# A change to a kernel

A Trainium2 kernel in raw Bass. Each change is traced through the code before it is run; then its result is given, and at the end why.

## The inputs

From the reference program:

~~~python
kernel_name = 'mk_vit_tower_d2_tok_img1024_r4_d17c4e'
~~~

The reference program's inputs, by name, type and shape:

~~~text
x: float32 [16, 3, 96, 96]
L0_tok_W: float32 [256, 768]
L0_tok_b: float32 [256]
L0_tok_cls_token: float32 [1, 1, 256]
L0_tok_pos_embed: float32 [1, 37, 256]
L0_attn_W_kv: float32 [256, 64]
L0_attn_g_kv: float32 [64]
L0_attn_W_kdec: float32 [64, 256]
L0_attn_W_vdec: float32 [64, 256]
L0_attn_W_q: float32 [256, 128]
L0_attn_W_qdec: float32 [128, 256]
L0_attn_W_krope: float32 [256, 512]
L0_attn_W_qrope: float32 [128, 512]
L0_attn_W_o: float32 [256, 256]
L0_ffn_shared_up: float32 [1, 256, 1024]
L0_ffn_shared_down: float32 [1, 1024, 256]
L0_ffn_routed_up: float32 [8, 256, 1024]
L0_ffn_routed_down: float32 [8, 1024, 256]
L0_ffn_router_w: float32 [256, 8]
L1_attn_w_in: float32 [256, 256]
L1_attn_w_x: float32 [256, 96]
L1_attn_w_dt: float32 [64, 256]
L1_attn_b_dt: float32 [256]
L1_attn_A_log: float32 [256, 16]
L1_attn_Dp: float32 [256]
L1_ffn_gate_weight: float32 [64, 256]
L1_ffn_e_bias: float32 [64]
L1_ffn_w1: float32 [64, 128, 256]
L1_ffn_w2: float32 [64, 256, 128]
L1_ffn_w3: float32 [64, 128, 256]
L1_ffn_shared_gate: float32 [256, 256]
L1_ffn_shared_up: float32 [256, 256]
L1_ffn_shared_down: float32 [256, 256]
~~~

## The kernel

This version passes the check below. Parts that the changes do not touch are left out, as marked.

~~~python
from contextlib import ExitStack
import numpy as np
import concourse.bass as bass
from concourse import mybir
F32 = mybir.dt.float32
BF16 = mybir.dt.bfloat16
ALU = mybir.AluOpType
ACT = mybir.ActivationFunctionType
AX = mybir.AxisListType
P = 128
B = 16
T = 37
NT = B * T
# ... lines 14 to 21 left out
NH, HD, RD = 16, 16, 32
R_KV, R_Q = 64, 128
SCALE = float(HD + RD) ** -0.5
IMGS = 3
GR = IMGS * T
GROUPS = [(g * GR, min(GR, NT - g * GR)) for g in range(-(-NT // GR))]
NG = len(GROUPS)
MASKED = -1e30
PROBS = 4
SCR_ROPE = 16 * NT + NG * NH * 32 + 2 * NT + 2 * NT + 4 * P
# ... lines 32 to 73 left out
def vit_tower(nc, A, out):
    ctx = ExitStack()
    with ctx:
        def sb(name, shape, dt=F32):
            return ctx.enter_context(nc.sbuf_tensor(name, shape, dt))
        def sem(name):
            return ctx.enter_context(nc.semaphore(name))
        PS = ctx.enter_context(nc.psum_tensor("PS", [P, 8, 512], F32))
# ... lines 82 to 89 left out
        ident = sb("ident", [P, P])
# ... lines 91 to 93 left out
        maskb = sb("maskb", [GR, 4, GR], BF16)
        before = sb("before", [P, 8, 8])
# ... lines 96 to 139 left out
        (qk, vpad, OT, kvn, qc, wkac, rt) = views(
            (P, (2, 4, 2, NT)), (GR, (NG, NH, 32)), (P, (2, NT)), (R_KV, (NT,)), (P, (NT,)), (R_KV, (4, P)),
            (P, (2, 4, NT)))
        rope_at = SCR_ROPE
        prob = scratch[0:GR, rope_at:rope_at + PROBS * 8 * GR].rearrange("p (b h n) -> p b h n", b=PROBS, h=8)
        probT = scratch[0:GR, rope_at + PROBS * 8 * GR:rope_at + (PROBS + 4) * 8 * GR].rearrange("p (b h n) -> p b h n", b=4, h=8)
        assert rope_at + (PROBS + 4) * 8 * GR <= SCR
# ... lines 147 to 157 left out
        mx = sb("mx", [GR, NH])
        rsum = sb("rsum", [GR, 2, NH])
# ... lines 160 to 205 left out
            (32 + NS, (NT,)), (NS, (NT,)), (NS, (NT,)), (96, (NT,)),
            (P, (BA, NT)), (P, (STATES, 2, NT)), (P, (RING, NT)), (P, (2, NT)), (P, (CROWS, NT)))
        rows_c = nc.dram_tensor("rows_c", (NS, NT), F32, kind="Internal").ap()
        inp3 = sb("inp3", [96, NT], BF16)
        a_neg = sb("a_neg", [P, 2, NS])
        zerosb = sb("zerosb", [P, 512], BF16)
        w1s = sb("w1s", [P, SLOTS1, W1C])
        (silu_g, hT1, posm1, xe1, xeT1, ysp, hTs, sgs, acc_sb) = views(
            (P, (2, FIRST)), (P, (SLOTS1, NT)), (P, (NTILE, NR1 + 1)), (P, (2, 2, XGW)), (P, (2, 2 * MC)), (P, (2, D)),
            (P, (2, MC)), (P, (2, MC)), (P, (2, NTILE, D)))
        wsp = w0dn[:, :, :, :].rearrange("p s f d -> p (s f d)")[:, 0:GROUP * W1C].rearrange("p (q w) -> p q w", q=GROUP)
        oh = sb("oh", [P, 2, NTILE, MC], BF16)
        iota1 = sb("iota1", [P, TS])
        negslot = sb("negslot", [P, 1])
        tokens = sb("tokens", [P, NTILE + 1, 3], BF16)
        found = sb("found", [P, 2])
        idx_nxt = sb("idx_nxt", [P, 2], mybir.dt.uint32)
        idx_cur = sb("idx_cur", [P, 2, 2], mybir.dt.uint32)
        gate_cur = sb("gate_cur", [P, 2])
        xg = nc.dram_tensor("xg", (XROWS, XGW), F32, kind="Internal").ap()
        acc = [nc.dram_tensor(f"acc{q}", (XROWS, D), F32, kind="Internal").ap() for q in range(2)]
        scores = sb("scores", [P, NTILE, NR1])
        sfc = sb("sfc", [P, NTILE, NR1])
# ... lines 229 to 234 stand in the diff
        gates1 = sb("gates1", [P, NTILE, NR1 + 2])
        validb = sb("validb", [P, NTILE], BF16)
        early_b = sb("early_b", [P, NTILE, 3], BF16)
        upto = sb("upto", [NR1, NR1])
        place = sb("place", [NR1, NS1])
        numbers = sb("numbers", [NR1, 3])
        kept = sb("kept", [NR1, 1])
        dense = sb("dense", [NR1, 3])
        active = sb("active", [NR1, 4])
        rank_n = sb("rank_n", [NR1, 4])
        onehot = sb("onehot", [NR1, NLIST])
        sums_f = sb("sums_f", [1, 6])
        loops_f = sb("loops_f", [1, 4])
        counts = sb("counts", [1, 2])
        lists = sb("lists", [1, LM_AT + 1], mybir.dt.int32)
        patch_in = [sem(f"patch_in{k}") for k in range(KP)]
        pos_in = sem("pos_in")
        attn_in = sem("attn_in")
        attn2_in = sem("attn2_in")
        route_in = sem("route_in")
        scan_in = sem("scan_in")
        embed_mm = sem("embed_mm")
        dve_step = sem("dve_step")
        act_step = sem("act_step")
        var_ready = sem("var_ready")
        std_ready = sem("std_ready")
        shift_ready, xn_ready, xn_act = sem("shift_ready"), sem("xn_ready"), sem("xn_act")
        xT_mm = sem("xT_mm")
        xT_lo = sem("xT_lo")
        xT_hi = sem("xT_hi")
        sq_rms_ready, rrms_qc_ready, kvrow_kvn_ready = (
            sem(n) for n in ("sq_rms_ready", "rrms_qc_ready", "kvrow_kvn_ready"))
        kvq_mm = sem("kvq_mm")
        rope_mm, rope_read, rope_done = sem("rope_mm"), sem("rope_read"), sem("rope_done")
# ... lines 269 to 275 stand in the diff
        route0_mm, route0_step, r0_exp = sem("route0_mm"), sem("route0_step"), sem("r0_exp")
        up_in = [sem(f"up_in{s}") for s in range(SLOTS0 + 1)]
        dn_in = [sem(f"dn_in{s}") for s in range(SLOTS0 + 1)]
        dve_zeroed = sem("dve_zeroed")
        tail_ready = sem("tail_ready")
        items_ready, slots_ready, sorted_out = sem("items_ready"), sem("slots_ready"), sem("sorted_out")
        xe_in = [sem(f"xe_in{s}") for s in range(SLOTS0)]
        y_out = [sem(f"y_out{s}") for s in range(SLOTS0)]
        yg_in = [[sem(f"yg_in{k}_{t}") for t in range(NTILE)] for k in range(K0)]
        pool_passed = sem("pool_passed")
        xeT_mm, xeT_ready = sem("xeT_mm"), sem("xeT_ready")
        yT_ready, yback_mm = sem("yT_ready"), sem("yback_mm")
        up_mm, gelu_done, y_mm, y_taken = sem("up_mm"), sem("gelu_done"), sem("y_mm"), sem("y_taken")
        late_mm = sem("late_mm")
        u_mm = sem("u_mm")
        dtw_mm, dtw_ready = sem("dtw_mm"), sem("dtw_ready")
        bc_mm, b_c_ready = sem("bc_mm"), sem("b_c_ready")
        inp_part, inp_rest = sem("inp_part"), sem("inp_rest")
        rows_out, cb_in = sem("rows_out"), [sem(f"cb_in{q}") for q in range(2)]
        sp_taken_max = sem("sp_taken_max")
        dt_mm, sp_abs, sp_ln = sem("dt_mm"), sem("sp_abs"), sem("sp_ln")
        spexp_ready = sem("spexp_ready")
        dt_ready, dtu_ready, a_exp, a_ring_ready = sem("dt_ready"), sem("dtu_ready"), sem("a_exp"), sem("a_ring_ready")
        g_mm, inp_ready, du_ready = sem("g_mm"), sem("inp_ready"), sem("du_ready")
# ... lines 300 to 326 left out
        YT_PARTS = ((0, 3 * P), (3 * P, NT - 3 * P))
# ... lines 328 to 370 left out
        def _(sp):
# ... lines 372 to 376 left out
            sp.dma_start(ident[:, :], A["ident"]).then_inc(pos_in, 16)
# ... lines 378 to 400 left out
            for s, (a, b) in ((0, (0, part)), (1, (part, part + 3 * P)), (1, (part + 3 * P, 2 * part))):
                sp.dma_start(rows_by_expert[a:b].rearrange("(p r) d -> p r d", p=P),
                             zeros[:, :].unsqueeze(1).broadcast_to([P, (b - a) // P, D])).then_inc(y_out[s], 16)
# ... lines 404 to 435 left out
            sp.dma_start(xg[NT:XROWS, :].rearrange("(p r) d -> p (r d)", r=2).rearrange("p (q w) -> p q w", w=2 * XGW // 4),
                         zeros[0:(XROWS - NT) // 2, 0:2 * XGW // 4].unsqueeze(1).broadcast_to(
# ... lines 438 to 441 left out
            sp.dma_start(cb[:, 0:2, :], rows_c[0:2, :].unsqueeze(0).broadcast_to([P, 2, NT])).then_inc(cb_in[0], 16)
            for n in range(2, NS):
# ... lines 444 to 447 left out
                sp.dma_start(cb[:, n % CROWS, :], rows_c[n].unsqueeze(0).broadcast_to([P, NT])).then_inc(cb_in[n % 2], 16)
# ... lines 449 to 471 left out
            sp.dma_start(xg[4 * P:NT, D:XGW], gates1[0:ROWS[4], 4, :]).then_inc(xg_in, 16)
            def load_experts(i, at, items):
                for s in range(SLOTS1):
                    x = i * 2 + (4 + s)
                    e = load_up(bass.ds(at(i, s), 1), x, s)
                    if items:
                        for q in range(2):
                            load_sparse(i, 2 * s + q)
                    load_down(e, x, s)
            with sp.Fori(0, short) as i:
                load_experts(i, lambda i, s: i * 2 + (HE + s), True)
            with sp.Fori(short, wide) as i:
                load_experts(i, lambda i, s: (i - short) * 2 + (FE + 2 + s), True)
            with sp.Fori(wide, both) as i:
                load_experts(i, lambda i, s: (i - wide) * 2 + (ME + s), True)
            load_experts(both, lambda i, s: mids * 2 + (ME + s), False)
            for q in range(2):
                sp.wait_ge(acc_done[q], both * 32 + 16 * ZEROED)
                sp.dma_start(acc_sb[:, q, 0:4, :], acc[q][0:4 * P, :].rearrange("(p t) d -> p t d", t=4)).then_inc(acc_in[q], 16)
                sp.dma_start(acc_sb[0:ROWS[4], q, 4, :], acc[q][4 * P:NT, :]).then_inc(acc_in[q], 16)
            for t in (4, 0, 2):
                store_rows(sp, t, both)
            sp.wait_ge(out_done, 16 * NTILE)
# ... lines 495 to 500 stand in the diff
            return rt_c if k % 3 == 2 else rt[:, k % 3]
        @block.gpsimd
        def _(pool):
            nc.gpsimd.memset(vpad[:, :, :, :], 0.0).then_inc(pool_zeroed, 1)
            nc.gpsimd.memset(zeros[:, :], 0.0).then_inc(pool_zeroed, 1)
            for k in range(7):
                u, odd = divmod(k, 2)
                m, r = 2 * (u // 2) + odd, rope_buffer(k)
# ... lines 509 to 521 stand in the diff
                for j in range(2):
                    nc.gpsimd.indirect_dma_start(
                        xe[:, s, j * D:(j + 1) * D], None, xrow,
                        bass.IndirectOffsetOnAxis(ap=idx0[:, s, j:j + 1], axis=0)).then_inc(xe_in[s], 16)
            for s in range(SLOTS0):
                pool.wait_ge(y_out[s], ROWS_ZEROED[s])
            pool.wait_ge(items_ready, 2)
            iters0 = pool.value_load(items[0:1, ITERS_AT:ITERS_AT + 1], min_val=2, max_val=PAIRS0 + 1)
            pool.wait_ge(tail_ready, 1)
            before_last = [pool.value_load(items[0:1, BEFORE_LAST + s:BEFORE_LAST + s + 1], min_val=0,
                                           max_val=PAIRS0) for s in range(SLOTS0)]
            pool.wait_ge(xe_in[0], 32)
            pool.wait_ge(up_in[0], 16)
            for t in range(NTILE):
                for k in range(K0):
                    nc.gpsimd.indirect_dma_start(
                        rows_by_expert, bass.IndirectOffsetOnAxis(ap=slots[0:ROWS[t], k, t:t + 1], axis=0),
                        xn[0:ROWS[t], t, :], None).then_inc(sorted_out, 16)
            pool.wait_ge(sorted_out, 16 * NTILE * K0)
            with pool.Fori(0, iters0) as i:
                for s in range(SLOTS0):
                    pool.wait_ge(xeT_mm, i * SLOTS0 + (s + 1))
                    pool.dma_start(xe[:, s, :].rearrange("p (j d) -> p j d", j=2),
                                   by_expert[i * SLOTS0 + (SLOTS0 + s)].rearrange("j p d -> p j d")).then_inc(xe_in[s], 16)
# ... lines 546 to 562 left out
            for q in range(2):
                for z in range(ZEROED):
                    pool.dma_start(acc[q][3 * P * z:3 * P * (z + 1), :].rearrange("(p r) d -> p r d", r=3),
                                   zeros[:, :].unsqueeze(1).broadcast_to([P, 3, D])).then_inc(acc_done[q], 16)
# ... lines 567 to 613 left out
        def _(act):
            steps = [0]
            def link(ins):
                steps[0] += 1
                ins.then_inc(act_step, 1)
                act.wait_ge(act_step, steps[0])
            def layernorm(l):
# ... lines 621 to 630 left out
                nc.scalar.copy(xT[:, 1, a * P:b * P], PS[:, XT_BANK[l] + 1, 0:(b - a) * P]).then_inc(xT_hi, 1)
            layernorm(0)
            for t in range(NTILE):
                act.wait_ge(kvq_mm, t + 1)
                nc.scalar.activation(kvsq[:, t, :], PS[:, KV_BANK[t], 0:R_KV], ACT.Square,
                                     accum_out=ssq[:, t:t + 1]).then_inc(sq_rms_ready, 1)
            act.wait_ge(sq_rms_ready, NTILE)
            nc.scalar.activation(rms[:, :], ssq[:, :], ACT.Sqrt, bias=RMS_EPS, scale=1.0 / R_KV).then_inc(sq_rms_ready, 1)
            act.wait_ge(rrms_qc_ready, 1)
            for t in range(NTILE):
                nc.scalar.activation(kvrow[:, t, :], PS[:, KV_BANK[t], 0:R_KV], ACT.Copy,
                                     scale=rrms[:, t:t + 1]).then_inc(kvrow_kvn_ready, 1)
            act.wait_ge(kvq_mm, NTILE + 2)
            nc.scalar.activation(kvn, PS[0:R_KV, 4:6, :].rearrange("p b n -> p (b n)")[:, 0:NT], ACT.Copy,
                                 scale=g_kv[:, 0:1]).then_inc(kvrow_kvn_ready, 1)
            act.wait_ge(pool_zeroed, 1)
            def v_of(i, g0, n, rows):
                src = PS[0:rows, V_BANK[i], (g0 % 2) * D:(g0 % 2 + n) * D].rearrange("p (g q r j d) -> p r (g q) j d", g=n, q=2, r=2, j=4)
                dst = vpad[0:rows, g0:g0 + n].rearrange("p g (q r j) c -> p r (g q) j c", q=2, r=2, j=4)
                for r in range(2):
                    last = nc.scalar.copy(dst[:, r, :, :, HD * r:HD * (r + 1)], src[:, r])
                return last
            def keep_v(i):
                act.wait_ge(v_mm, i + 1)
                if i < NG // 2 - 1:
                    v_of(i, 2 * i, 2, GR).then_inc(v_ready, 1)
                else:
# ... lines 658 to 675 stand in the diff
                p = prob[0:rows, u % PROBS, :, 0:rows]
                act.wait_ge(s_shift, u // 2 + 1)
                nc.scalar.activation(p, p, ACT.Exp).then_inc(exp_ready, 1)
            def keep_transposed(u, qs=(0, 1)):
                g, x = divmod(u, 2)
                rows = GROUPS[g][1]
                if g >= 2:
                    act.wait_ge(pv_mm, g - 1)
                for q in qs:
                    k = 2 * u + q
                    act.wait_ge(pt_mm, k + 1)
                    nc.scalar.copy(probT[0:rows, u % 4, 4 * q:4 * q + 4, 0:rows],
                                   PS[0:rows, 4 + k % 2, 0:4 * GR].rearrange("p (c n) -> p c n", c=4)[:, :, 0:rows]).then_inc(pt_ready[q], 1)
# ... lines 689 to 696 stand in the diff
                    keep_v(1)
                    keep_v(2)
                if g:
                    keep_transposed(2 * g - 1, (0,))
                exps(2 * g + 1)
                if g >= 2:
                    keep_output(g - 2)
                if g == NG - 1:
                    nc.scalar.activation(rms[:, :], ssq[:, :], ACT.Sqrt, bias=RMS_EPS, scale=1.0 / R_KV)
                keep_transposed(2 * g)
            keep_output(NG - 2)
            keep_transposed(2 * NG - 1, (0,))
            keep_output(NG - 1)
            layernorm(1)
            act.wait_ge(route0_step, 1)
            nc.scalar.activation(lg0[:, :, :], lg0[:, :, :], ACT.Exp).then_inc(r0_exp, 1)
            act.wait_ge(dtw_mm, 2)
            act.wait_ge(dve_zeroed, 2)
            nc.scalar.copy(dtlow_w[:, :], PS[0:R_DT, 5, 0:D]).then_inc(dtw_ready, 1)
            for w in range(2):
                last = nc.scalar.copy(bc_w[:, :, 32 * w:32 * w + NS],
                                      PS[:, 5, D:D + 4 * NS].rearrange("p (k w n) -> p k w n", k=2, w=2)[:, :, w, :])
            last.then_inc(dtw_ready, 1)
# ... lines 720 to 738 left out
            nc.scalar.copy(dt_w[:, :, :].rearrange("p k n -> p (k n)"), PS[:, 5, :]).then_inc(dtw_ready, 1)
# ... lines 740 to 755 left out
            for n in range(NS):
                for c in range(2):
# ... lines 758 to 765 left out
                    if k == 0:
                        act.wait_ge(bc_mm, 1)
                        for m in range(2):
                            nc.scalar.copy(bT[32 * m:32 * m + NS, 0:HALF], PS[64 * m:64 * m + NS, 4 + m, 0:HALF]).then_inc(b_c_ready, 1)
                if n == 0:
                    for m in range(2):
                        nc.scalar.copy(cT[:, half(m)], PS[64 * m + 32:64 * m + 32 + NS, 4 + m, 0:HALF]).then_inc(b_c_ready, 1)
                    act.wait_ge(inp_ready, 2)
                    nc.scalar.copy(inp3[0:NS, :], inpT).then_inc(inp_part, 1)
                if n == 1:
                    act.wait_ge(inp_rest, 1)
                    nc.scalar.copy(inp3[32:32 + NS, :], rest[32:32 + NS, :]).then_inc(inp_part, 1)
                if n == 2:
                    act.wait_ge(inp_rest, 2)
                    nc.scalar.copy(inp3[64:64 + NS, :], rest[64:64 + NS, :]).then_inc(inp_part, 1)
            nc.scalar.activation(rms[:, :], ssq[:, :], ACT.Sqrt, bias=RMS_EPS, scale=1.0 / R_KV)
            act.wait_ge(yT_mm, PATCHED + 1)
            for p, (c0, width) in enumerate(YT_PARTS):
                nc.scalar.copy(du[:, 0, c0:c0 + width], PS[:, 4 + p, 0:width]).then_inc(lower_kept, 1)
            act.wait_ge(yT_mm, PATCHED + 2)
            nc.scalar.copy(du[:, 1, 0:YT_PARTS[0][1]], PS[:, 6, 0:YT_PARTS[0][1]]).then_inc(upper_kept[0], 1)
            layernorm(3)
            nc.scalar.activation(rms[:, :], ssq[:, :], ACT.Sigmoid)
            for p, (a, b) in enumerate(ROUTER_PARTS):
                n, rows = ((2, P), (1, ROWS[4]))[p]
                act.wait_ge(xn_ready, 3 * 3 + 2 + p)
                nc.scalar.copy(h[0:rows, 4 * p:4 * p + n, :].rearrange("p t d -> p (t d)"),
# ... lines 793 to 796 left out
            def silu_part(x, part, bank, n, c0, width):
                act.wait_ge(gu_mm, x * 2 + n)
                return nc.scalar.activation(silu_g[:, part, 0:width], PS[:, bank, 0:width], ACT.Silu)
            def silu_of(x, halves=(0, 1), parts=PARTS1):
                for n in halves:
                    c0, width = parts[n]
                    silu_part(x, n, 2 * n, n + 1, c0, width).then_inc(silu_ready, 1)
            def silu_of_first(x, s):
                silu_part(x, s, 2 * s, 2, 0, FIRST).then_inc(silu_ready, 2)
            def keep_items(hh, q):
                act.wait_ge(t_mm, hh * 2 + (q + 1))
                nc.scalar.copy(xeT1[:, q, :], PS[:, 6 + q, 0:2 * MC]).then_inc(xeT1_ready, 1)
# ... lines 809 to 846 left out
        def _(dve):
# ... lines 848 to 853 left out
            def link(ins):
                step(ins)
                settle()
            def layernorm(l, last_tile, first_of_last=None):
# ... lines 858 to 865 left out
                link(nc.vector.reciprocal(rstd[:, a:b], std[:, a:b]))
# ... lines 867 to 876 left out
                def normalize_last():
                    dve.wait_ge(std_ready, 2 * l + 2)
                    link(nc.vector.reciprocal(rstd[:, b:NTILE], std[:, b:NTILE]))
# ... lines 880 to 892 left out
            def rank_of(score):
                sj = score.unsqueeze(2).broadcast_to([P, NTILE, 8, 8])
                se = score.unsqueeze(3).broadcast_to([P, NTILE, 8, 8])
                step(nc.vector.tensor_tensor(cmp_gt[:, :, :, :], sj, se, ALU.is_gt))
                link(nc.vector.tensor_tensor(cmp_eq[:, :, :, :], sj, se, ALU.is_equal))
                link(nc.vector.tensor_tensor(cmp_eq[:, :, :, :].rearrange("p t e j -> p t (e j)"),
                                             cmp_eq[:, :, :, :].rearrange("p t e j -> p t (e j)"),
                                             before[:, :, :].rearrange("p e j -> p (e j)").unsqueeze(1).broadcast_to([P, NTILE, 64]),
                                             ALU.mult))
                link(nc.vector.tensor_tensor(cmp_gt[:, :, :, :], cmp_gt[:, :, :, :], cmp_eq[:, :, :, :], ALU.add))
                link(nc.vector.tensor_reduce(rank[:, :, :], cmp_gt[:, :, :, :], AX.X, ALU.add))
# ... lines 904 to 921 left out
            step(nc.vector.memset(rsum[:, :, :], 0.0))
            dve.wait_ge(sq_rms_ready, NTILE + 1)
            settle()
            nc.vector.reciprocal(rrms[:, :], rms[:, :]).then_inc(rrms_qc_ready, 1)
# ... lines 926 to 929 left out
            def rope_product(k, j, bank, tab):
                return nc.vector.tensor_tensor(
                    rope_buffer(k)[:, j, :].rearrange("p (n b t) -> p n b t", n=2, t=T),
                    PS[:, bank:bank + 2, 0:HALF].rearrange("p n (b t) -> p n b t", t=T),
                    (ropet if k % 4 >= 2 else ropeq)[:, tab, :].unsqueeze(1).unsqueeze(1).broadcast_to([P, 2, 8, T]), ALU.mult)
# ... lines 935 to 938 left out
                    dve.wait_ge(rope_mm, tile + 1)
                    if part == 0:
                        for odd in range(2):
                            k = 2 * unit + odd
                            if k >= 3:
                                dve.wait_ge(rope_done, k - 2)
                            rope_product(k, 1, bank, 2 + odd)
                            last = rope_product(k, 2, bank, 4 + odd)
                    else:
                        odd = part - 1
                        rope_product(2 * unit + odd, 0, bank, odd)
                        last = rope_product(2 * unit + odd, 3, bank, 2 + odd)
                    last.then_inc(rope_read, 1)
            dve.wait_ge(rope_read, 12)
            r = rope_buffer(7)
            nc.vector.tensor_tensor(qk[:, 1, 3, 0, :], r[:, 0, :], r[:, 1, :], ALU.subtract)
            nc.vector.tensor_tensor(qk[:, 1, 3, 1, :], r[:, 2, :], r[:, 3, :], ALU.add).then_inc(rope_add, 1)
            def scores_in(g, a, b):
                rows = GROUPS[g][1]
                return PS[0:rows, a:b, 0:4 * GR].rearrange("p j (m n) -> p j m n", m=4)[:, :, :, 0:rows]
            def shift_scores(g):
                rows = GROUPS[g][1]
                u = 2 * g + 1
                dve.wait_ge(s_mm, g + 1)
                for j in range(2):
                    bank = score_bank(g, j)
                    nc.vector.tensor_reduce(mx[0:rows, 4 * j:4 * j + 4], scores_in(g, bank, bank + 1)[:, 0], AX.X, ALU.max,
                                            negate=True).then_inc(max_ready, 1)
                m8 = mx[0:rows, 8:16].rearrange("p (j m) -> p j m", j=2)
                link(nc.vector.tensor_reduce(m8, scores_in(g, 2, 4), AX.X, ALU.max, negate=True))
                if u >= PROBS:
# ... lines 970 to 985 stand in the diff
                                        ALU.add).then_inc(h_attn, 1)
                dve.wait_ge(h_attn, t + 1)
                step(nc.vector.bn_stats(stats[:, t, :], h[:, t, :]))
            def keep_transposed(u):
                g, x = divmod(u, 2)
                rows = GROUPS[g][1]
                if g >= 2:
                    dve.wait_ge(pv_mm, g - 1)
                dve.wait_ge(pt_mm, 2 * u + 2)
                nc.vector.tensor_copy(probT[0:rows, u % 4, 4:8, 0:rows],
                                      PS[0:rows, 5, 0:4 * GR].rearrange("p (c n) -> p c n", c=4)[:, :, 0:rows]).then_inc(pt_ready[1], 1)
            for g in range(NG):
# ... lines 998 to 1008 stand in the diff
            dve.wait_ge(route0_mm, 1)
            logits = PS[:, 7, 0:NTILE * 8].rearrange("p (t e) -> p t e", t=NTILE)
            def over_e(v, n=8):
                return v[:, :].unsqueeze(2).broadcast_to([P, NTILE, n])
            link(nc.vector.tensor_reduce(r5[:, :], logits, AX.X, ALU.max))
            nc.vector.tensor_tensor(lg0[:, :, :], logits, over_e(r5), ALU.subtract).then_inc(route0_step, 1)
            dve.wait_ge(r0_exp, 1)
            link(nc.vector.tensor_reduce(r5[:, :], lg0[:, :, :], AX.X, ALU.add))
            link(nc.vector.reciprocal(r5[:, :], r5[:, :]))
            link(nc.vector.tensor_tensor(p0[:, :, :], lg0[:, :, :], over_e(r5), ALU.mult))
            dve.wait_ge(route_in, 11 * 16)
            rank_of(p0[:, :, :])
            nc.vector.scalar_tensor_tensor(chosen0b[:, :, :], rank[:, :, :], float(K0), over_e(validb), ALU.is_lt,
                                           ALU.mult).then_inc(route0_step, 1)
            for tiles in EARLY:
                a, b = tiles[0], tiles[-1] + 1
                nc.vector.tensor_tensor(h[:, a:b, :], h[:, a:b, :], xn[:, a:b, :], ALU.add).then_inc(y_taken, 1)
            step(nc.vector.tensor_tensor(h[:, LATE[0]:NTILE, :], h[:, LATE[0]:NTILE, :], xn[:, LATE[0]:NTILE, :], ALU.add))
            step(nc.vector.memset(ones16[:, :], 1.0))
            dve.wait_ge(route0_mm, 2)
            earlier0 = PS[:, 7, 64:64 + NTILE * 8].rearrange("p (t e) -> p t e", t=NTILE)
            tokens_of = PS[:, 7, 112:120]
            step(nc.vector.tensor_scalar(sized[:, 0, :], tokens_of, float(TSS), None, ALU.is_gt))
# ... lines 1032 to 1035 left out
            link(nc.vector.tensor_tensor(nitems2[:, :, :], sized[:, :, :],
                                         nitems[:, :].unsqueeze(1).broadcast_to([P, 2, 8]), ALU.mult))
# ... lines 1038 to 1041 left out
            step(nc.vector.tensor_tensor(place2[:, :, :],
                                         place[0:1, 0:ITEMS0].rearrange("p (i s) -> p s i", s=SLOTS0)[:, 0:1, :].broadcast_to([1, 2, PAIRS0]),
                                         upto_items[0:1, :, 7:8].broadcast_to([1, 2, PAIRS0]), ALU.is_le))
            link(nc.vector.tensor_scalar(first_row[:, :, :], first_slot[:, :, :], float(TS), 1.0, ALU.mult, ALU.add))
            step(nc.vector.tensor_reduce(counts[:, 0:2], place2[:, :, :], AX.X, ALU.add))
            link(nc.vector.tensor_tensor(first_row[:, :, :], first_row[:, :, :], sized[:, :, :], ALU.mult))
            link(nc.vector.tensor_tensor(first_row[:, 0, :], first_row[:, 0, :], first_row[:, 1, :], ALU.add))
            link(nc.vector.tensor_tensor(slot_of[:, :, :], earlier0,
                                         first_row[:, 0:1, :].broadcast_to([P, NTILE, 8]), ALU.add))
# ... lines 1051 to 1060 left out
            link(nc.vector.tensor_reduce(slot_in[:, :, :], in_reach[:, :, :, :], AX.X, ALU.add))
# ... lines 1062 to 1064 left out
            def match_slots(s):
                nc.vector.tensor_tensor(oh0[:, s, :, :], iota1[:, :].unsqueeze(1).broadcast_to([P, NTILE, TS]),
                                        slot_in[:, s, :].unsqueeze(2).broadcast_to([P, NTILE, TS]),
                                        ALU.is_equal).then_inc(route0_step, 1)
            def rows_of_slots(s):
                dve.wait_ge(route0_mm, 3 + s)
                link(nc.vector.tensor_reduce(found0[:, s, :], PS[0:HS, 7, 128 + 4 * s:132 + 4 * s].rearrange("p (j c) -> p j c", j=2),
                                             AX.X, ALU.add))
                nc.vector.tensor_scalar(idx0[:, s, :], found0[:, s, :], float(NT - 1), None, ALU.min).then_inc(slots_ready, 1)
            match_slots(0)
            step(nc.vector.tensor_tensor(item_cmp[:, 0:SLOTS0, :], flat_upto[0:1, :].unsqueeze(1).broadcast_to([1, SLOTS0, 16]),
                                         place[0:1, 0:SLOTS0].unsqueeze(2).broadcast_to([1, SLOTS0, 16]), ALU.is_lt))
            settle()
            link(nc.vector.tensor_reduce(item_e[:, 0:SLOTS0], item_cmp[:, 0:SLOTS0, :], AX.X, ALU.add))
# ... lines 1079 to 1085 left out
            link(nc.vector.tensor_tensor(item_cmp[:, :, :], flat_upto[0:1, :].unsqueeze(1).broadcast_to([1, NIT0, 16]),
                                         place[0:1, 0:NIT0].unsqueeze(2).broadcast_to([1, NIT0, 16]), ALU.is_lt))
            step(nc.vector.tensor_scalar(big_f[:, :], counts[:, 0:1], 1.0, None, ALU.max))
            link(nc.vector.tensor_reduce(item_e[:, :], item_cmp[:, :, :], AX.X, ALU.add))
# ... lines 1090 to 1097 left out
            link(nc.vector.tensor_reduce(counts[:, 0:1], last_first[:, :], AX.X, ALU.max))
            link(nc.vector.tensor_scalar(cmp_items[:, :, :], place[0:1, 0:ITEMS0].rearrange("p (i s) -> p s i", s=SLOTS0),
                                         counts[:, 0:1], None, ALU.is_le))
            link(nc.vector.tensor_reduce(before_last_f[:, :], cmp_items[:, :, :], AX.X, ALU.add))
            nc.vector.tensor_copy(items[:, BEFORE_LAST:BEFORE_LAST + SLOTS0], before_last_f[:, :]).then_inc(tail_ready, 1)
            for k in range(K0):
                link(nc.vector.tensor_tensor(rank[:, :, :], slot_of[:, :, :],
                                             slots8[:, :, k:k + 1].broadcast_to([P, NTILE, 8]), ALU.is_equal))
                link(nc.vector.tensor_tensor(rank[:, :, :], rank[:, :, :], p0[:, :, :], ALU.mult))
                link(nc.vector.tensor_reduce(gate_k[:, k, :], rank[:, :, :], AX.X, ALU.add))
# ... lines 1108 to 1227 left out
            for x in (slice(c0, c0 + width) for c0, width in YT_PARTS):
                nc.vector.tensor_tensor(hc[:, 3 + (NS - 1) % 3, x], hs[:, (NS - 1) % STATES, 1, x], cb[:, (NS - 1) % CROWS, x],
                                        ALU.mult).then_inc(hc_ready, 1)
            c0, width = YT_PARTS[1]
            dve.wait_ge(yT_mm, PATCHED + 3)
            nc.vector.tensor_copy(du[:, 1, c0:c0 + width], PS[:, 7, 0:width]).then_inc(upper_kept[1], 1)
# ... lines 1234 to 1244 left out
            def hidden(x, slot, halves=(0, 1), parts=PARTS1):
                for n in halves:
                    c0, width = parts[n]
                    dve.wait_ge(silu_ready, x * 2 + (n + 1))
                    nc.vector.tensor_tensor(hT1[:, slot, c0:c0 + width], silu_g[:, n, 0:width], PS[:, 2 * n + 1, 0:width],
# ... lines 1250 to 1269 left out
            for p, (a, b) in enumerate(ROUTER_PARTS):
                dve.wait_ge(sig_ready, p + 1)
                link(nc.vector.tensor_tensor(sfc[:, a:b, :], scores[:, a:b, :],
                                             e_bias[:, :].unsqueeze(1).broadcast_to([P, b - a, NR1]), ALU.add))
                for t in range(a, b):
                    for g in range(NGRP):
                        step(nc.vector.max(top8g[:, t * NGRP + g, :], sfc[:, t, 8 * g:8 * g + 8]))
# ... lines 1277 to 1288 left out
            link(nc.vector.tensor_tensor(tmp[:, :, :].rearrange("p t (g e) -> p (t g) e", g=NGRP),
                                         sfc[:, :, :].rearrange("p t (g e) -> p (t g) e", g=NGRP),
                                         gscore[:, :, :].rearrange("p t g -> p (t g)").unsqueeze(2).broadcast_to([P, NTILE * NGRP, 8]),
                                         ALU.mult))
            for t in range(NTILE):
                step(nc.vector.max(top8[:, t, :], tmp[:, t, :]))
            settle()
            for t in range(NTILE):
                step(nc.vector.match_replace(tmp[:, t, :], top8[:, t, :], tmp[:, t, :], REMOVED))
            settle()
            nc.vector.tensor_scalar(chosenb[:, :, :], tmp[:, :, :], REMOVED, None, ALU.is_equal).then_inc(choice_ready, 1)
# ... lines 1300 to 1328 left out
            for k, n in enumerate((NDS // 2, NDM // 2, NDF // 2, NS1 // GROUP)):
                step(nc.vector.tensor_reduce(sums_f[:, k:k + 1], PS[0:1, 7, at:at + n], AX.X, ALU.add))
# ... lines 1331 to 1344 left out
            link(nc.vector.scalar_tensor_tensor(scores[:, :, :], tmp[:, :, :], REMOVED, scores[:, :, :], ALU.is_equal, ALU.mult))
            link(nc.vector.tensor_reduce(r5[:, :], scores[:, :, :], AX.X, ALU.add))
            link(nc.vector.tensor_scalar(r5[:, :], r5[:, :], 1e-20, None, ALU.add))
            link(nc.vector.reciprocal(r5[:, :], r5[:, :]))
# ... lines 1349 to 1356 left out
            step(nc.vector.scalar_tensor_tensor(chosen[:, :, :], tmp[:, :, :], REMOVED, over_e(validb, NR1), ALU.is_equal, ALU.mult))
# ... lines 1358 to 1365 left out
            def match_items(at, hh):
                for q in range(2):
# ... lines 1368 to 1370 left out
                    nc.vector.tensor_tensor(
                        oh[:, q, :, :], iota1[:, 0:MC].unsqueeze(1).broadcast_to([P, NTILE, MC]),
                        posm1[:, :, bass.ds(col, 1)].broadcast_to([P, NTILE, MC]), ALU.is_equal).then_inc(oh_ready, 1)
            def rows_of_items(n, bank=5):
                dve.wait_ge(l_mm, n)
                got = PS[:, bank, 0:6].rearrange("p (q c) -> p q c", q=2)
                nc.vector.tensor_reduce(found[:, :], got[:, :, 0:2], AX.X, ALU.add).then_inc(row_steps, 1)
# ... lines 1378 to 1463 left out
        def _(pe):
# ... lines 1465 to 1468 left out
            def transpose_xn(l, tiles, fill=0):
                for t in tiles:
                    xn_landed(pe, l, t)
                    for c in range(2):
                        bank, at = (XT_BANK[l] + c, t) if t < NTILE - 1 else (XT_BANK[l] + 2, c)
                        last = nc.tensor.transpose(PS[:, bank, at * P:(at + 1) * P],
                                                   xn[:, t, c * P:(c + 1) * P], ident[:, :])
# ... lines 1476 to 1509 left out
            for t in range(NTILE):
                pe.wait_ge(kvrow_kvn_ready, t + 1)
                last = nc.tensor.transpose(PS[0:R_KV, 4 + t // 4, (t % 4) * P:(t % 4 + 1) * P], kvrow[:, t, :], ident[:, :])
# ... lines 1513 to 1534 left out
            def scores_start(g, quads=(0, 1, 2, 3)):
                rows = GROUPS[g][1]
                for j in quads:
                    mm(PS[0:rows, score_bank(g, j), 0:4 * GR].rearrange("p (m n) -> p m n", m=4)[:, :, 0:rows], identb[0:rows, 0:rows],
                       maskb[0:rows, :, 0:rows], start=True, stop=False)
            def scores_of(g, m):
                c0, rows = GROUPS[g]
                for ab in range(2):
                    for j in range(4):
                        r = slice(32 * j, 32 * j + 32)
                        last = mm(PS[0:rows, score_bank(g, j), m * GR:m * GR + rows], qk[r, 0, m, ab, c0:c0 + rows], qk[r, 1, m, ab, c0:c0 + rows],
                                  start=False, stop=m == 3 and ab == 1)
                return last
            def next_scores(g):
# ... lines 1549 to 1551 left out
                pe.wait_ge(exp_ready, 3 * g - 2)
# ... lines 1553 to 1555 left out
                if not other:
                    pe.wait_ge(exp_ready, 3 * g - 1)
                    scores_start(g, (1,))
                for m in range(4):
                    last = scores_of(g, m)
                last.then_inc(s_mm, 1)
            pe.wait_ge(rope_read, 10)
            scores_start(0)
            for m in range(2):
                pe.wait_ge(rope_done, 3 + m)
                scores_of(0, m)
            def make_v(i):
                for g in (2 * i, 2 * i + 1):
                    c0, rows = GROUPS[g]
                    last = mm(PS[0:rows, V_BANK[i], (g % 2) * D:(g % 2 + 1) * D], kvn[:, c0:c0 + rows], wvdec[:, :],
                              start=True, stop=True)
                last.then_inc(v_mm, 1)
            pe.wait_ge(rope_read, 11)
            make_v(0)
            pe.wait_ge(rope_done, 7)
            scores_of(0, 2)
            pe.wait_ge(rope_add, 1)
            scores_of(0, 3).then_inc(s_mm, 1)
            make_v(1)
            pe.wait_ge(rope_read, 12)
# ... lines 1581 to 1587 stand in the diff
                        pe.wait_ge(pt_ready[q], u)
                    for y in range(4):
                        last = nc.tensor.transpose(PS[0:rows, 4 + k % 2, y * GR:y * GR + rows], prob[0:rows, u % PROBS, 4 * q + y, 0:rows],
                                                   ident[0:rows, 0:rows])
                    last.then_inc(pt_mm, 1)
            def times_v(g):
# ... lines 1594 to 1599 stand in the diff
                    for j in range(4):
                        last = mm(PS[32 * j:32 * j + 32, 7, (m // 2) * GR:(m // 2) * GR + rows], vpad[0:rows, g, 4 * m + j, :],
                                  probT[0:rows, (2 * g + j // 2) % 4, 4 * (j % 2) + m, 0:rows], start=m % 2 == 0, stop=m % 2 == 1)
                last.then_inc(pv_mm, 1)
            def project_out(t):
                pe.wait_ge(o_ready, t + 2)
                if t < 3:
                    if t:
                        pe.wait_ge(h_attn, t)
                else:
                    pe.wait_ge(exp_ready, 3 * NG - 1)
                for m in range(2):
                    last = mm(PS[0:ROWS[t], WO_BANK[t], 0:D], OT[:, m, t * P:t * P + ROWS[t]], wo[:, m, :], start=m == 0, stop=m == 1)
                last.then_inc(wo_mm, 1)
            def scan_low_weights():
                for e in range(2):
                    last = mm(PS[0:R_DT, 5, 0:D], w_x[:, e, 0:R_DT], w_inT[:, e, :], start=e == 0, stop=e == 1)
                last.then_inc(dtw_mm, 1)
            def scan_bc_weights():
                for k in range(2):
                    for e in range(2):
                        last = mm(PS[:, 5, D + k * 2 * NS:D + (k + 1) * 2 * NS], w_inT[:, e, k * P:(k + 1) * P], w_x[:, e, R_DT:R_DT + 2 * NS],
                                  start=e == 0, stop=e == 1)
                last.then_inc(dtw_mm, 1)
# ... lines 1624 to 1629 left out
            for g in range(NG):
                if g + 1 < NG:
# ... lines 1632 to 1645 left out
            times_v(NG - 1)
# ... lines 1647 to 1688 left out
            def transpose_item(s, width):
                for j, n in enumerate(PART[width]):
                    for c in range(2):
                        last = nc.tensor.transpose(PS[:, 7, c * TS + j * HS:c * TS + j * HS + n],
                                                   xe[0:n, s, j * D + c * P:j * D + (c + 1) * P], ident[0:n, 0:n])
# ... lines 1694 to 1711 left out
            def rows_back(i, s):
                pe.wait_ge(y_taken, i * SLOTS0 + (2 * NE + s))
                pe.wait_ge(yT_ready, i * (SLOTS0 * 2) + (2 * s + 2))
                for c in range(2):
                    for j, n in enumerate(PART[TS]):
                        last = nc.tensor.transpose(PS[0:n, 6, j * D + c * P:j * D + (c + 1) * P],
                                                   yT[:, c, j * HS:j * HS + n], ident[:, :])
# ... lines 1719 to 1795 left out
            def add_to_yT(src, c, parts=(0, 1), start=False):
                for p in parts:
                    c0, width = YT_PARTS[p]
                    last = mm(PS[:, 4 + 2 * c + p, 0:width], ident[:, :], src[:, c0:c0 + width], start=start, stop=True,
                              skip_group_check=True)
                return last
            def add_h(c):
                for p, tiles in enumerate(((0, 1, 2), (3, 4))):
                    for t in tiles:
                        at = t * P - YT_PARTS[p][0]
                        mm(PS[:, 4 + 2 * c + p, at:at + ROWS[t]], h[0:ROWS[t], t, c * P:(c + 1) * P], ident[0:ROWS[t], 0:ROWS[t]],
                           start=False, stop=True, skip_group_check=True)
            def y_rows(c, tiles):
                for t in tiles:
                    last = nc.tensor.transpose(PS[0:ROWS[t], t // 2, (t % 2) * D + c * P:(t % 2) * D + (c + 1) * P],
                                               du[:, c, t * P:t * P + ROWS[t]], ident[:, :])
# ... lines 1812 to 1874 left out
            def expert_up_part(s, n, j, bank=None, done=1, parts=PARTS1, steps=(0, 1)):
                c0, width = parts[n]
                for c in steps:
                    w = (2 * j + c) * F1
                    last = mm(PS[:, (2 * n if bank is None else bank) + j, 0:width], w1s[:, s, w:w + F1], xT[:, c, c0:c0 + width],
# ... lines 1880 to 1939 left out
            def transpose_rows(hh, s, q):
                pe.wait_ge(xe1_in[q], hh * 16 + 16)
                pe.wait_ge(ysp_ready, hh * 2 + (q + 1))
                for c in range(2):
                    last = nc.tensor.transpose(PS[:, 6 + q, c * MC:(c + 1) * MC], xe1[:, s, q, c * P:(c + 1) * P], ident[:, :])
# ... lines 1945 to 2031 left out
def shape_constants():
    bf = np.dtype("bfloat16")
    f = np.float32
    r = np.arange(GR)
# ... lines 2036 to 2050 left out
    before = np.broadcast_to(np.tril(np.ones((8, 8), f), -1), (P, 8, 8))
# ... lines 2052 to 2061 left out
    return dict(validb=valid.astype(bf), upto=np.triu(np.ones((NR1, NR1), f)),
                early_b=np.stack([valid, early, middle], 2).astype(bf),
                place=np.ascontiguousarray(np.broadcast_to(np.arange(1, NS1 + 1, dtype=f), (NR1, NS1))),
                iota1=np.ascontiguousarray(np.broadcast_to(np.arange(1, TS + 1, dtype=f), (P, TS))),
                negslot=-(NT + np.arange(MC, dtype=f)).reshape(P, 1), tokens=tokens.astype(bf),
                numbers=np.stack([e, e + 1, np.ones(NR1, f)], 1),
                ident=np.eye(P, dtype=f), identb=np.eye(P, dtype=f).astype(bf),
                onesb=np.ones((P, P), bf), upperb=np.triu(np.ones((P, P), f), 1).astype(bf),
                maskb=np.ascontiguousarray(np.broadcast_to(np.where(ok, 0.0, MASKED).astype(f)[:, None, :], (GR, 4, GR))).astype(bf),
# ... lines 2071 to 2074 left out
def head_quads(w, a, b, at):
    o = np.zeros((w.shape[0], 4, 4, 32), w.dtype)
    w4 = w.reshape(w.shape[0], 4, 4, w.shape[1] // NH)
# ... lines 2078 to 2084 left out
def kernel(**inputs):
    import concourse.bacc as bacc
    from concourse.bass_utils import run_bass_kernel_spmd
    I = {k: np.asarray(v) for k, v in inputs.items()}
# ... lines 2089 to 2100 left out
    a["wo"] = I["L0_attn_W_o"].reshape(2, 2, 4, HD, D).transpose(2, 1, 3, 0, 4).reshape(P, 2, D)
    a["wvdec"] = I["L0_attn_W_vdec"]
    a["wkac"] = head_quads(I["L0_attn_W_kdec"], 0, HD, 0)
# ... lines 2104 to 2107 left out
    a["wqa"] = head_quads(I["L0_attn_W_qdec"], 0, HD, 0) + head_quads(qr, 0, 16, 16)
# ... lines 2109 to 2122 left out
    a["e_bias"] = np.broadcast_to(I["L1_ffn_e_bias"], (P, NR1))
# ... lines 2124 to 2141 left out
~~~

## The check

Each version is built for the chip and then run in the instruction-level simulator with its race detector on. The run must end, and the outputs must be finite and agree with the reference within bounds. A version can fail by a data race, a semaphore race, a deadlock, NaN or inf, wrong values, a read of memory that it has not written, or a refusal by the build. The simulator fills memory that was never written with NaN and refuses most reads of bytes that still belong to an earlier tile. The race detector takes semaphore waits and drains, with what follows from them, as order. Queue order serves between TensorE's matmuls and transposes, except in the row-tile case below; on another engine it does not order a compute instruction's write after an earlier compute instruction's read, whatever the distance. It also counts as data races, when nothing orders them, two engines on one PSUM bank and 32-partition quadrant, reads included; two matmuls from different row tiles of one tiling mode into one bank and quadrant; and two Pool instructions in which different Q7 cores both read or both write the same 16 partitions, the cores being counted from each operand's start partition. A wait on an engine's compute instruction covers its earlier compute instructions. Most reads of SBUF or PSUM bytes last written under another tensor's name are refused, padding included.

## Change 1, to the kernel above

~~~diff
--- before.py
+++ after.py
@@ -229,6 +229,7 @@
         top8g = sb("top8g", [P, NTILE * NGRP, 8])
         gscore = sb("gscore", [P, NTILE, NGRP])
         tmp = sb("tmp", [P, NTILE, NR1])
+        rinv = [a[0:GR, 0:4, :].rearrange("p t e -> p (t e)") for a in (sfc, tmp)]
         top8 = sb("top8", [P, NTILE, 8])
         chosen = sb("chosen", [P, NTILE, NR1])
         chosenb = sb("chosenb", [P, NTILE, NR1], BF16)
@@ -269,7 +270,7 @@
         v_mm, v_ready, pool_zeroed = sem("v_mm"), sem("v_ready"), sem("pool_zeroed")
         s_mm, s_shift, max_ready = sem("s_mm"), sem("s_shift"), sem("max_ready")
         exp_ready, rope_add = sem("exp_ready"), sem("rope_add")
-        sums_ready, p_ready = sem("sums_ready"), sem("p_ready")
+        sums_ready, o_copied = sem("sums_ready"), sem("o_copied")
         pt_mm, pt_ready = sem("pt_mm"), [sem(f"pt_ready{q}") for q in range(2)]
         pv_mm, o_ready, wo_mm = sem("pv_mm"), sem("o_ready"), sem("wo_mm")
         h_attn = sem("h_attn")
@@ -495,6 +496,8 @@
         KV_BANK = (0, 6, 7, 5, 1)
         WO_BANK = (6, 6, 6, 0, 1)
         V_BANK = (4, 5, 7)
+        def parts_of_7(q, rows):
+            return PS[:, 7, q * GR:(q + 2) * GR].rearrange("p (m n) -> p m n", m=2)[:, :, 0:rows]
         def score_bank(g, j):
             return 6 if j == 1 and g in (1, 3) else j
         def rope_buffer(k):
@@ -509,13 +512,6 @@
                 pool.wait_ge(rope_read, 3 * u + 2 + odd)
                 nc.gpsimd.tensor_tensor(qk[:, u % 2, m, 0, :], r[:, 0, :], r[:, 1, :], ALU.subtract)
                 nc.gpsimd.tensor_tensor(qk[:, u % 2, m, 1, :], r[:, 2, :], r[:, 3, :], ALU.add).then_inc(rope_done, 1)
-            for u in range(2 * NG):
-                g, x = divmod(u, 2)
-                rows = GROUPS[g][1]
-                pool.wait_ge(sums_ready, u + 1)
-                nc.gpsimd.tensor_tensor(prob[0:rows, u % PROBS, :, 0:rows], prob[0:rows, u % PROBS, :, 0:rows],
-                                        rsum[0:rows, g % 2, 8 * x:8 * x + 8].unsqueeze(2).broadcast_to([rows, 8, rows]),
-                                        ALU.mult).then_inc(p_ready, 1)
             pool.wait_ge(xg_in, ROWS_IN)
             for s in range(SLOTS0):
                 pool.wait_ge(slots_ready, 2 + s)
@@ -658,18 +654,21 @@
                     v_of(i, 2 * i, 1, GR)
                     v_of(i, 2 * i + 1, 1, GROUPS[-1][1]).then_inc(v_ready, 1)
             keep_v(0)
+            def sum_at(i):
+                j, m = divmod(i, 4)
+                return 8 * (m // 2) + 2 * j + m % 2
             def exps_of_heads(g):
                 rows = GROUPS[g][1]
                 if 2 * g >= PROBS:
                     act.wait_ge(pt_mm, 2 * (2 * g - PROBS) + 2)
-                    act.wait_ge(p_ready, 2 * (g - 2) + 1)
+                    act.wait_ge(sums_ready, g - 1)
                 for j in range(2):
                     act.wait_ge(max_ready, 2 * g + j + 1)
                     for i in range(4 * j, 4 * j + 4):
                         last = nc.scalar.activation(prob[0:rows, (2 * g) % PROBS, i, 0:rows],
                                                     PS[0:rows, score_bank(g, j), (i % 4) * GR:(i % 4) * GR + rows], ACT.Exp,
                                                     bias=mx[0:rows, i:i + 1],
-                                                    accum_out=rsum[0:rows, g % 2, i:i + 1])
+                                                    accum_out=rsum[0:rows, g % 2, sum_at(i):sum_at(i) + 1])
                     last.then_inc(exp_ready, 1)
             def exps(u):
                 rows = GROUPS[u // 2][1]
@@ -689,8 +688,7 @@
             def keep_output(g):
                 c0, rows = GROUPS[g]
                 act.wait_ge(pv_mm, g + 1)
-                nc.scalar.copy(OT[:, :, c0:c0 + rows],
-                               PS[:, 7, 0:2 * GR].rearrange("p (m n) -> p m n", m=2)[:, :, 0:rows]).then_inc(o_ready, 1)
+                nc.scalar.copy(OT[:, :, c0:c0 + rows], parts_of_7(0, rows)).then_inc(o_copied, 1)
             for g in range(NG):
                 exps_of_heads(g)
                 if g == 0:
@@ -970,16 +968,21 @@
                     dve.wait_ge(pt_mm, 2 * (u - PROBS) + 2)
                 nc.vector.tensor_tensor(prob[0:rows, u % PROBS, :, 0:rows].rearrange("p (j m) n -> p j m n", j=2), scores_in(g, 2, 4),
                                         m8.unsqueeze(3).broadcast_to([rows, 2, 4, rows]), ALU.add).then_inc(s_shift, 1)
-            def invert_sums(u):
-                g, x = divmod(u, 2)
+            def invert_sums(g):
                 rows = GROUPS[g][1]
-                rs = rsum[0:rows, g % 2, 8 * x:8 * x + 8]
-                dve.wait_ge(exp_ready, 3 * g + 2 + x)
-                if x:
-                    if g >= 2:
-                        dve.wait_ge(p_ready, u - 3)
-                    link(nc.vector.tensor_reduce(rs, prob[0:rows, u % PROBS, :, 0:rows], AX.X, ALU.add))
-                nc.vector.reciprocal(rs, rs).then_inc(sums_ready, 1)
+                dve.wait_ge(exp_ready, 3 * g + 3)
+                link(nc.vector.tensor_reduce(rsum[0:rows, g % 2, :].rearrange("p (q j r) -> p j q r", q=2, j=4)[:, 2:4],
+                                             prob[0:rows, (2 * g + 1) % PROBS, :, 0:rows].rearrange("p (j q r) n -> p j q r n", j=2, q=2),
+                                             AX.X, ALU.add))
+                if g >= 2:
+                    dve.wait_ge(pv_mm, g - 1)
+                nc.vector.reciprocal(rinv[g % 2][0:rows, :].rearrange("p (n d) -> p n d", d=HD),
+                                     rsum[0:rows, g % 2, :].unsqueeze(2).broadcast_to([rows, NH, HD])).then_inc(sums_ready, 1)
+            def norm_output(g):
+                c0, rows = GROUPS[g]
+                dve.wait_ge(o_copied, g + 1)
+                nc.vector.tensor_tensor(OT[:, :, c0:c0 + rows], OT[:, :, c0:c0 + rows], parts_of_7(2, rows),
+                                        ALU.mult).then_inc(o_ready, 1)
             def add_attention(t):
                 dve.wait_ge(wo_mm, t + 1)
                 nc.vector.tensor_tensor(h[0:ROWS[t], t, :], PS[0:ROWS[t], WO_BANK[t], 0:D], h[0:ROWS[t], t, :],
@@ -998,11 +1001,15 @@
                 shift_scores(g)
                 if g:
                     keep_transposed(2 * g - 1)
-                invert_sums(2 * g)
+                    invert_sums(g - 1)
+                if g >= 2:
+                    norm_output(g - 2)
                 if g >= 4:
                     add_attention(g - 4)
-                invert_sums(2 * g + 1)
             keep_transposed(2 * NG - 1)
+            invert_sums(NG - 1)
+            norm_output(NG - 2)
+            norm_output(NG - 1)
             for t in range(NG - 4, NTILE - 1):
                 add_attention(t)
             layernorm(1, lambda: add_attention(NTILE - 1))
@@ -1581,7 +1588,7 @@
             make_v(2)
             def transpose_p(u):
                 rows = GROUPS[u // 2][1]
-                pe.wait_ge(p_ready, u + 1)
+                pe.wait_ge(exp_ready, 3 * (u // 2) + 2 + u % 2)
                 for q in range(2):
                     k = 2 * u + q
                     if k >= 2:
@@ -1594,6 +1601,11 @@
                 rows = GROUPS[g][1]
                 if g:
                     pe.wait_ge(o_ready, g)
+                pe.wait_ge(sums_ready, g + 1)
+                for q in range(2):
+                    nc.tensor.transpose(PS[:, 7, (2 + q) * GR:(2 + q) * GR + rows],
+                                        rinv[g % 2][0:rows, q * P:(q + 1) * P],
+                                        ident[0:rows, 0:rows])
                 for q in range(2):
                     pe.wait_ge(pt_ready[q], 2 * g + 2)
                 for m in range(4):
~~~

### Trace

1. The diff, hunk by hunk.
 - `rinv`: two views of `sfc` and `tmp`, `[GR, 4*NR1]`.
 - `p_ready` removed, `o_copied` added.
 - `parts_of_7(q, rows)`: bank 7, columns `q*GR` to `(q+2)*GR`.
 - Pool: the normalising loop over `prob` removed.
 - ACT: `sum_at(i)` reorders `rsum`; the slot wait becomes `sums_ready >= g-1`.
 - ACT: `keep_output` increments `o_copied`.
 - DVE: `invert_sums(g)` per group, writing `rinv`; new `norm_output(g)` multiplies `OT` in place and increments `o_ready`.
 - DVE loop reordered, with a tail.
 - PE: `transpose_p` waits on `exp_ready`; `times_v` waits on `sums_ready` and adds two transposes into bank 7.

2. Sizes. NT = 592 and GR = 111, so NG = 6 and the last group has 37 rows. `WO_BANK` and `ROWS[4]` give NTILE = 5. The reciprocal's output needs `NH*HD` = 256 columns, so NR1 must be 64. `tmp` is split `(g e)` with e = 8 and g = NGRP, and an 8-wide choice over groups fits NGRP = 8; NR1 = 64 is consistent with two 128-column halves. `parts_of_7(2)` covers columns 222 to 444, below 512. No SBUF is added, and the semaphore count is unchanged.

3. Does the order of `rsum` match the rows of `OT`? `v_of` splits the vpad head index as `(q r j)` and puts data in columns `HD*r`. `times_v` uses vpad index `4*m+j`, output partitions `32*j` and column block `m//2`. With m = 2q+r, a value sits in part q at partition 32j+16r+d. The transpose of `rinv` columns `q*P..` puts entry n = 8q+2j+r there. `sum_at(i)` gives 8(m//2)+2j+m%2, the same. For i=6: j=1, m=2, slot 10; formula 8+2+0 = 10. The second half uses `"p (q j r) -> p j q r"[:, 2:4]` against prob heads `(j q r)`, hence j = 2, 3. `probT` selects unit `j//2` and head `4*(j%2)+m`, in agreement.

4. Operand legality. The reduce input splits h as j, q, r with steps 4, 2 and 1 of GR, which collapse; its output has three free dims. `norm_output` has one PSUM input and one SBUF input, within the Trainium skill's PSUM limit for VectorE. The transposes are fp32, `[rows,128]` with `ident[0:rows,0:rows]`, the same form as `transpose_item`. All start at partition 0.

5. Can bank 7's `start=True` spoil the transposed inverses? Per the Trainium skill's PSUM page, `first_mm` clears bits, not data, in the bank and quadrants. The m=0 and m=2 starts clear bits over columns 222 to 444, but nothing accumulates there afterwards. The m=2 start already clears the bits of finished m=0/1 columns that ACT then reads. Data survive.

6. Bank 7 conflicts. First trip: `make_v(2)` fills bank 7 and ACT's `keep_v(2)` reads it. The new transposes come before the `pt_ready` waits; are they early? They wait `sums_ready >= 1`; that reciprocal follows `exp_ready >= 3`, whose third increment is `exps(1)`, after `keep_v(2)` on ACT. Ordered. Middle trip, g=3: `times_v(3)` waits `o_ready >= 3`, which is `norm_output(2)`, itself after `o_copied >= 3`. So both readers have finished. ACT reads after `pv_mm`, DVE after `o_copied`; they never overlap. Row tiles all begin at row 0.

7. `rinv` reuse. `reciprocal(g)` for g >= 2 waits `pv_mm >= g-1`, covering the transposes of g-2. The PE reads after `sums_ready >= g+1`. All 256 columns of `rows` partitions are written under `sfc` or `tmp` themselves. The later router writes follow on DVE after `o_copied`, hence after all transposes.

8. `rsum` reuse. ACT's accumulators for g wait `sums_ready >= g-1`, reciprocal g-2. DVE's reduce for g overwrites what reciprocal g-2 read; DVE queue order would not suffice. It waits `exp_ready >= 3g+3`, and ACT reached that only after `sums_ready >= g-1`. Closed through ACT. Reduce to reciprocal is linked.

9. `prob` slots without Pool. ACT's `(2g)%4` write waits `pt_mm` of unit 2g-4; no other engine reads that slot after the exps. DVE's shift into unit u waits `pt_mm` for u-4, and the DVE reduce that read u-4 is linked, so complete. `transpose_p(u)` waits `exp_ready` 3g+2 for even u and 3g+3 for odd u, exactly the producing exps.

10. What else did `p_ready` carry? Through `sums_ready` it covered DVE's `keep_transposed(2g-1)` before unit 2g. The explicit `pt_ready[q] >= u` wait covers that. `pt_ready[1]` alternates ACT and DVE, but each increment needs a `pt_mm` issued after the preceding value was awaited, so no mixed meeting. For k=1 in bank 5, the old chain reached only `exp_ready >= 2`, before `keep_v(1)` on ACT; that order therefore never came from `p_ready`, and the deciding PE lines are left out. Pool now reaches `xg_in` earlier, but its gathers still wait `slots_ready`, set much later by DVE.

11. `o_ready` moved to DVE. `project_out(t)` waits t+2: t=0 needs groups 0 and 1, t=4 needs 6. Bank 6 in `project_out(0)` relied on ACT having passed `exps_of_heads(3)`; `o_copied` 2 comes from `keep_output(1)` in ACT trip 3, so DVE's increment carries it on.

12. Can it deadlock? PE loop lines are left out; compare requirements. Old `o_ready` g-1 needed ACT trip g, with `exps(2g+1)` (thus `shift_scores(g)`) and `keep_transposed(2g-1)`. New `norm_output(g-2)` in DVE trip g needs that plus `invert_sums(g-1)`: `exp_ready` 3g and `pv_mm` g-2, both earlier. `times_v(g)` already needed DVE's `keep_transposed(2g+1)` through `pt_ready[1]`; `invert_sums(g)` is the next call. ACT's `sums_ready >= g-1` is met in DVE trip g-1. Tail: `times_v(4)` needs `sums_ready` 5 and `o_ready` 4 from DVE trip 5; `keep_output(4)` then feeds `norm_output(4)`, `times_v(5)`, `norm_output(5)`. `invert_sums(5)` precedes them and needs `pv_mm` 4. No cycle appears.

13. Weighing. No fault was reached. The riskiest new access is the pair of transposes into bank 7 ahead of the `pt_ready` waits; `pe.wait_ge(sums_ready, g + 1)` with `o_ready` closes it. The remaining doubt lies in left-out PE lines. The forecast is a pass.

Verdict before the run: it passes the check (chance of passing: 86 in 100).

### Result

The version failed with a data race.

~~~text
RaceCondition: Single-core race (core 0)
WRITE(mx) without proper synchronization with prior op READ(mx) which is Activation instruction #24, but this WRITE is only synchronized with Activation instructions through #23.
Prior Instruction I-1500 : ACT Activation wait:S[max_ready]>=2 out=[dt.float32@scratch_set+15868:[[22528, 111], [1, 111]], dt.float32@rsum_set+2:[[32, 111], [1, 1]]] in=[dt.float32@PS_set+512:[[4096, 111], [1, 111]], dt.float32@mx_set+4:[[16, 111], [1, 1]], 1, 0] func=ActivationFunctionType.Exp 
Current Instruction I-2383 : DVE TensorReduce out=[dt.float32@mx_set+4:[[16, 111], [1, 4]]] in=[dt.float32@PS_set+3072:[[4096, 111], [111, 4], [1, 111]]] op=AluOpType.max axis=AxisListType.X negate=True  update:S[max_ready]++1
~~~

## Trying a fix

The DVE reduce I-2383 writes `mx+4` from offset 3072, bank 6: `shift_scores(1)`, j=1. The earlier ACT exp I-1500 reads `mx+4` as bias, with bank 1 and `max_ready>=2`: `exps_of_heads(0)`, i=4. DVE is ordered only through ACT #23, while that read is #24. `s_mm` brings at most `exp_ready >= 3*g - 2`; at g=1 the second scores go to bank 6, so the printed wait for 3g-1 is skipped. The old `invert_sums` calls waited 3g+2 and 3g+3 before the next trip. The change moved `invert_sums(g - 1)` behind `shift_scores(g)`. A repair must wait for each half's exps before overwriting `mx`. The `m8` half also lost its explicit cover; likely `s_mm` still orders it, but a wait on `s_shift` makes that certain.

~~~diff
--- before.py
+++ after.py
@@ -961,7 +961,11 @@
                 for j in range(2):
                     bank = score_bank(g, j)
+                    if g:
+                        dve.wait_ge(exp_ready, 3 * g - 2 + j)
                     nc.vector.tensor_reduce(mx[0:rows, 4 * j:4 * j + 4], scores_in(g, bank, bank + 1)[:, 0], AX.X, ALU.max,
                                             negate=True).then_inc(max_ready, 1)
                 m8 = mx[0:rows, 8:16].rearrange("p (j m) -> p j m", j=2)
+                if g:
+                    dve.wait_ge(s_shift, g)
                 link(nc.vector.tensor_reduce(m8, scores_in(g, 2, 4), AX.X, ALU.max, negate=True))
                 if u >= PROBS:
~~~

For g=1 and j=1 DVE now waits `exp_ready >= 2`, which follows all four reads of `mx[4:8]`; later groups scale alike. The counts come from `exps_of_heads(g - 1)`, which needs only DVE work of earlier trips, so no cycle arises. The wait on `s_shift` counts DVE's own earlier increments. No space or semaphore is added. The remaining risk is a second hidden race around bank 7 or in left-out PE lines; the printed orders there hold. Chance of passing: 84 in 100.

The patched version passed the check.

The run confirms that the race is gone; the patched version was not run on a chip. The j=1 wait is the cure. The j=0 wait repeats PE's printed one, and the `s_shift` wait guards `m8`, where no race was shown. From g=2 on, the `link` in `invert_sums(g - 2)`, called in trip g-1 after the shift, already orders the read of `m8`. So `m8` lost its cover at g=1 at most, and there the cover by `s_mm` was guessed from left-out lines. "at most `exp_ready >= 3*g - 2`" is false where `if not other` holds: PE then waits 3g-1. The definition of `other` is left out, but the message bears out that the wait is skipped at g=1: DVE is ordered through ACT #23, the last exp of j=0, which gives only `exp_ready` 1.

## Why change 1 failed

The Trainium skill's architecture page gives the rule: engines synchronise only through semaphores. Program position on DVE therefore says nothing about ACT's reads of `mx`, and a chip has the hazard too.

Before the change, the two inversions of each trip waited for all three `exp_ready` increments of that group, so the next maxima could not overtake its exps. That protection was a side effect of where the calls stood.

How far values would move is not run: one bias feeds both an exponential and its sum, so a wrong shift may partly cancel.

The trace in hindsight. No step visited `mx`. Step 1 noted "DVE loop reordered, with a tail", but step 10 asked only "What else did `p_ready` carry?". The `exp_ready` waits in the removed `invert_sums` body were never listed as protection for the next trip. Steps 8 and 9 checked `rsum` and `prob`, and step 12 treated the reorder only as a deadlock question, so write-after-read on ACT's bias operand went unasked.

The printed code was enough to raise the question: `score_bank(1, 1)` is 6, so group 1 need not wait for bank 1 to be read. The left-out definition of `other` and order of the PE loop kept it from being settled there. Step 13's choice of the bank 7 transposes as the riskiest access, and its pass, were wrong as a result. The recounts in steps 3, 6 and 8 hold.

To carry over. When a call that waits on another engine is moved past the next trip's work in a loop, list each buffer that trip overwrites, here the single-buffered `mx`, and recompute which semaphore value still covers its last reader.
